# A change to a kernel

A Trainium2 kernel in raw Bass. Each change is traced through the code before it is run; then its result is given, and at the end why.

## The inputs

The reference program's inputs, by name, type and shape:

~~~text
x: float32 [6250, 256]
src: int32 [200000]
dst: int32 [200000]
L0_gnn_W1: float32 [256, 256]
L0_gnn_att_src1: float32 [4, 64]
L0_gnn_att_dst1: float32 [4, 64]
L0_gnn_b1: float32 [256]
L0_gnn_W2: float32 [256, 256]
L0_gnn_att_src2: float32 [1, 256]
L0_gnn_att_dst2: float32 [1, 256]
L0_gnn_b2: float32 [256]
L0_ffn_gate_w: float32 [256, 8]
L0_ffn_gate_b: float32 [8]
L0_ffn_W1: float32 [8, 256, 512]
L0_ffn_b1: float32 [8, 512]
L0_ffn_W2: float32 [8, 512, 256]
L0_ffn_b2: float32 [8, 256]
~~~

## The kernel

This version passes the check below. Parts that the changes do not touch are left out, as marked.

~~~python
import concourse.bass as bass
from concourse import mybir
from contextlib import ExitStack
F32 = mybir.dt.float32
I32 = mybir.dt.int32
BF16 = mybir.dt.bfloat16
U32 = mybir.dt.uint32
ALU = mybir.AluOpType
ACT = mybir.ActivationFunctionType
AX = mybir.AxisListType
RMAX = bass.bass_isa.ReduceOp.max
P = 128
N = 6250
E = 200000
D = 256
HEADS = 4
HID = 512
EXPERTS = 8
NT = -(-N // P)
LAST = N - (NT - 1) * P
W = 128
G = W // P
WINDOWS = -(-E // W)
WROWS = -(-WINDOWS // 16) * 16
# ... lines 25 to 38 stand in the diff
SAFE_SPREAD = 16.0
BIG = 1.0e30
ROUND = float(3 << 22)
LAST_KEY = float(1 << 24)
# ... lines 43 to 45 left out
TAIL = NT - DENSE
# ... lines 47 to 53 left out
    def __init__(self, eng, sem, base=0):
        self.eng, self.sem, self.base, self.n = eng, sem, base, 0
    def then_wait(self, instruction, carrier=None, before=0):
        self.n += 1
        instruction.then_inc(self.sem, 1)
        self.eng.wait_ge(self.sem, self.base + self.n)
        if carrier is not None:
            carrier.after_waits(before)
class Carrier:
    def __init__(self, eng, vector_or_gpsimd, cell, sem):
        self.eng, self.ops, self.cell, self.sem = eng, vector_or_gpsimd, cell, sem
# ... lines 65 to 73 left out
        for way in range(ways):
# ... lines 75 to 77 left out
def number(step):
    return isinstance(step, int)
def early(step):
    return number(step) and step < 2
def build(nc, x, src, dst, w1, a_src1, a_dst1, b1, w2, a_src2, a_dst2, b2,
          gate_w, gate_b, fw1, fb1, fw2, fb2, out):
    with ExitStack() as ctx:
# ... lines 85 to 89 left out
        keep.col = k("col", [P, P], F32)
        keep.minus_node = k("minus_node", [P, 1], F32)
        keep.node = k("node", [P, 1], F32)
# ... lines 93 to 98 left out
        keep.bank = [ctx.enter_context(nc.psum_tensor(f"bank{n}", [P, 512], F32)) for n in range(8)]
        keep.acc = k("acc", [P, NT + 1, D + HEADS], F32)
# ... lines 101 to 106 left out
        keep.table = [dram("table1", [NT * P, D + HEADS], F32), dram("table2", [NT * P, D + 1], F32)]
# ... lines 108 to 110 left out
        keep.back = dram("back", [(2 * TAIL + SLOT_TILES) * P, D], F32)
        keep.expert_row = dram("expert_row", [1, P], I32)
        with ExitStack() as edge_ctx:
            eb = keep.within(edge_ctx)
# ... lines 115 to 120 stand in the diff
            eb.wx = eb.sb("wx", [P, 2, D + 2 * HEADS], F32)
            eb.wx2 = eb.sb("wx2", [P, 2, D + 2], F32)
            eb.seg = eb.sb("seg", [P, NT + 1, HEADS], F32)
            start_phase(nc, keep, eb, x, src, dst, ((w1, a_src1, a_dst1), (w2, a_src2, a_dst2)))
            eb.rows = eb.sb("rows", [P, SETS, ST, D + HEADS], F32)
# ... lines 126 to 148 left out
class Buffers:
# ... lines 150 to 154 left out
    def sb(self, name, shape, dt):
        return self.ctx.enter_context(self.nc.sbuf_tensor(name, shape, dt))
    def sem(self, name):
        self.sems.append(self.nc.alloc_semaphore(name=name))
        return self.sems[-1]
# ... lines 160 to 163 left out
def start_phase(nc, kp, eb, x, src, dst, weights):
    main = E // W
    rest = E - main * W
    rows = WROWS // SPLIT
    R = D + HEADS
    C = D + 2 * HEADS
    SETS = 4
    TURN_2, COPY_2, FOLD_2, KEEP_2 = 1, 2, 3, 4
    COUNT_AT, RANK_AT, ITEMS_AT = 3, 5, 9
    BLOCK_AT = [12 + 35 * blk // 12 for blk in range(BLOCKS)]
    XSETS = 8
# ... lines 175 to 194 stand in the diff
        allowed = b.sb("allowed_pairs", [NT, 1], F32)
# ... lines 196 to 199 left out
        paired = b.sb("paired_to", [NT, 2], F32)
        single_to = b.sb("single_to", [NT, 2], F32)
        place_of = b.sb("low_and_offsets", [NT + 1, 3], F32)
        tile_id = b.sb("tile_id", [NT, 1], F32)
        by_rank = b.sb("tile_by_rank", [NT, NT], F32)
        past = b.sb("item_past", [NT, BLOCKS * P], F32)
# ... lines 206 to 214 stand in the diff
        wt = b.sb("wt", [P, 2, 2, D], F32)
# ... lines 216 to 226 left out
        const_done = b.sem("const_done")
# ... lines 228 to 235 left out
        win_ready = b.sem("win_ready")
        raw_in = [b.sem("raw_in0"), b.sem("raw_in1")]
        val_ready = b.sem("val_ready")
# ... lines 239 to 248 left out
        place_set = b.sem("place_columns_set")
# ... lines 250 to 255 stand in the diff
        w_in = [b.sem(f"w_in{n}") for n in range(2)]
# ... lines 257 to 279 left out
        by_step = lambda a, r: a[0:r, :].rearrange("t (s n) -> t s n", n=ST)
        with nc.Block(no_gpsimd_drain=True) as block:
            @block.gpsimd
            def _(pool):
                done = Done(pool, pool_done)
                done.then_wait(nc.gpsimd.memset(kp.ident[:, :], 0.0))
                nc.gpsimd.affine_select(out=kp.ident[:, :], in_=kp.ident[:, :], compare_op=ALU.not_equal, fill=1.0,
                                        base=0, pattern=[[-1, P]], channel_multiplier=1).then_inc(const_done, 1)
                nc.gpsimd.iota(kp.col[:, :], [[1, P]], base=0, channel_multiplier=0,
                               allow_small_or_imprecise_dtypes=True).then_inc(const_done, 1)
                nc.gpsimd.iota(kp.minus_node[:, :], [[0, 1]], base=0, channel_multiplier=-1,
# ... lines 291 to 300 stand in the diff
                               allow_small_or_imprecise_dtypes=True).then_inc(low_done, 1)
                pool.wait_ge(low_done, 2)
                nc.gpsimd.affine_select(out=low_key[:, 0:NT], in_=low_key[:, 0:NT], compare_op=ALU.not_equal, fill=LAST_KEY,
# ... lines 304 to 322 left out
                nc.gpsimd.affine_select(out=kp.lower[:, :], in_=kp.lower[:, :], compare_op=ALU.is_gt, fill=0.0,
                                        base=0, pattern=[[1, P]], channel_multiplier=-1).then_inc(const_done, 1)
                def gather(blk):
# ... lines 326 to 334 stand in the diff
                for t in range(NT):
                    if t == ITEMS_AT + 1:
                        pool.wait_ge(win_ready, 1)
# ... lines 338 to 345 left out
                def load(t):
                    if t % 2 == 1:
                        return
                    if t >= XSETS:
                        sp.wait_ge(y_ready, min(t - XSETS + 2, NT))
                    pair = t // 2 % (XSETS // 2)
                    if t == NT - 1:
                        sp.dma_start(xt[0:LAST, XSETS, :], x[t * P:N, :]).then_inc(x_in[pair], 16)
                    else:
                        sp.dma_start(xt[:, place(t):place(t) + 2, :],
                                     x[t * P:(t + 2) * P, :].rearrange("(a p) d -> p a d", p=P)).then_inc(x_in[pair], 16)
# ... lines 357 to 398 left out
            def _(dve):
# ... lines 400 to 440 left out
# ... lines 441 to 454 stand in the diff
                    done.then_wait(nc.vector.tensor_single_scalar(half[:, :], half[:, :], ROUND, ALU.add))
# ... lines 456 to 461 stand in the diff
                    done.then_wait(nc.vector.tensor_reduce(most[:, 0:1], less[:, 2, :], AX.X, ALU.add))
                    tt(items_to[:, 1:2], items_to[:, 0:1], length[:, NT:NT + 1], ALU.add)
                    done.then_wait(tt(most[:, 1:2], most[:, 0:1], half[:, NT:NT + 1], ALU.add))
                    done.then_wait(ts(allowed[:, :], items_to[:, 1:2], PAIRED / 2.0 / ST, 0.5 / ST - 0.5, ALU.mult, ALU.add))
                    done.then_wait(nc.vector.tensor_single_scalar(allowed[:, :], allowed[:, :], ROUND, ALU.add))
# ... lines 467 to 472 stand in the diff
                    done.then_wait(nc.vector.tensor_reduce(least[:, 0:1], under[:, :], AX.X, ALU.min))
                    done.then_wait(tt(least[:, 1:2], least[:, 0:1], excess[:, :], ALU.min))
# ... lines 475 to 481 stand in the diff
                    for some, ends in ((slice(0, PAIRED), paired), (slice(PAIRED, ST), single_to)):
                        at, over = by_step(within, NT)[:, :, some], by_step(past, NT)[:, :, some]
                        done.then_wait(ts(over, at, ends[:, 1:2], None, ALU.is_ge))
                        nc.vector.scalar_tensor_tensor(at, at, ends[:, 0:1], over, ALU.is_ge, ALU.subtract
                                                       ).then_inc(within_ready, 1)
                def place_items():
# ... lines 488 to 508 stand in the diff
                    nc.vector.tensor_copy(loc16[:, blk % 2, :], val[:, blk % 2, 1, :]).then_inc(loc_ready, 1)
# ... lines 510 to 533 left out
                for t in range(NT):
# ... lines 535 to 543 left out
                    if t == COUNT_AT:
# ... lines 545 to 550 stand in the diff
                        place_items()
# ... lines 552 to 554 left out
            def _(pe):
# ... lines 556 to 609 left out
                def spread_excess():
                    pe.wait_ge(excess_ready, 1)
# ... lines 612 to 617 stand in the diff
                                         place_of[:, :], start=True, stop=True)
# ... lines 619 to 704 left out
def shift_phase(nc, kp, eb, layer, heads):
    H = heads
    R = D + H
    with ExitStack() as ctx:
# ... lines 709 to 720 left out
        best = b.sb(f"slow_best_{layer}", [P, G * H], F32)
# ... lines 722 to 734 left out
        taken = b.sem(f"slow_taken_{layer}")
# ... lines 736 to 739 left out
        with nc.Block(no_gpsimd_drain=True) as block:
# ... lines 741 to 786 left out
            def _(dve):
# ... lines 788 to 809 left out
                is_wide = dve.value_load(wide[0:1, 0:1], min_val=0, max_val=1)
                with dve.If(is_wide > 0):
                    slow = Done(dve, slow_done)
# ... lines 813 to 821 stand in the diff
                        slow.then_wait(nc.vector.tensor_scalar(pen[:, :, :], pen[:, :, :], -1.0, BIG,
                                                               ALU.add, ALU.mult))
                        dve.wait_ge(row_in, (i + 1) * (16 * G))
                        for g in range(G):
                            for h in range(H):
                                last = nc.vector.tensor_scalar(cand[:, g, h, :], pen[:, g, :],
# ... lines 828 to 844 stand in the diff
                done.then_wait(nc.vector.scalar_tensor_tensor(eb.du[:, 0:NT, H:2 * H], z[:, :, 0:H], SLOPE,
# ... lines 846 to 863 left out
def edge_phase(nc, kp, eb, layer, heads, b1=None, x=None, b2=None, gate_w=None, gate_b=None, clear=None, ffn=None):
    H = heads
    R = D + H
    table = kp.table[layer - 1]
    PIECES = 2
# ... lines 869 to 877 stand in the diff
    SP_AT = DENSE_AT + 6
    CHUNKS = HID // P
    HALF = [range(0, 2), range(2, GROUP)]
    with ExitStack() as ctx:
        b = kp.within(ctx)
        idx = b.sb(f"idx_{layer}", [P, SETS, ST], I32)
        rows = eb.rows
        hit = b.sb(f"hit_{layer}", [P, SETS, ST, P], F32)
        hit_t = b.sb(f"hit_t_{layer}", [P, 2, ST, P], BF16)
# ... lines 887 to 906 left out
        summed = [b.sem(f"rows_summed_{layer}_half{half}") for half in range(2)]
        added = [b.sem(f"sums_added_{layer}_{m}") for m in range(len(UNITS))]
        dense_bank = kp.bank[0]
        weight = kp.bank[0][:, 0:ST * H].rearrange("p (n h) -> p n h", n=ST)
        col = kp.bank[1][:, 0:P]
        du_edge = kp.bank[1][:, P:P + ST * 2 * H].rearrange("p (n c) -> p n c", n=ST)
        du_bank = kp.bank[2]
        side = kp.bank[3]
        du_kept = b.sem(f"du_kept_{layer}")
        sum_bank = kp.bank[4:8]
# ... lines 917 to 936 left out
        else:
# ... lines 938 to 988 left out
# ... lines 989 to 994 stand in the diff
            return LAST_UNITS[half] if is_last(s) else HALVES[half]
        def rides(turn, lag=LAG):
            return not number(turn) or turn >= lag
        def grouped(eng, body, first, groups, ahead=False):
# ... lines 999 to 1017 left out
        with nc.Block(no_gpsimd_drain=True) as block:
            @block.sync
            def _(sp):
                if clear is not None:
                    sp.wait_ge(zeros_ready, 2)
                def load(s, way, turn):
                    if not early(s):
                        sp.wait_ge(gap_ready, s - 1)
                    step_rows = kp.loc_row[bass.ds(s * ST, ST), :]
                    sp.dma_start(loc[:, way, :], step_rows.rearrange("i w -> (i w)").unsqueeze(0).to_broadcast(
                        [P, ST * P])).then_inc(loc_in[way], 16)
                    if clear is not None:
                        sp.dma_start(clear[bass.ds(s * CLEAR, CLEAR), :], zeros[0:CLEAR, :]).then_inc(sent_zeroed, 16)
# ... lines 1031 to 1087 left out
                def store_mid(k):
                    sp.wait_ge(mid_ready, k + 1)
                    sp.dma_start(kp.mid[bass.ds(k * P, P), :], mid[:, :]).then_inc(mid_out, 16)
# ... lines 1091 to 1126 left out
                if first_layer:
                    for k in range(NT - 4, NT):
                        store_table(k)
# ... lines 1130 to 1136 stand in the diff
                    store_mid(NT - 2)
                    store_mid(NT - 1)
# ... lines 1139 to 1303 left out
                    act.wait_ge(kept, NT)
# ... lines 1305 to 1326 stand in the diff
                        if m == 4:
                            pe.wait_ge(added[0], s + 1)
# ... lines 1329 to 1431 left out
                    multiply(NT - 1)
# ... lines 1433 to 1438 stand in the diff
                    some = slice(pair * PAIR, (pair + 1) * PAIR)
                    nc.vector.tensor_tensor(
                        hit[:, way, some, :], col.unsqueeze(1).to_broadcast([P, PAIR, P]),
                        dst_at[:, way, some].unsqueeze(2).to_broadcast([P, PAIR, P]),
                        ALU.is_equal).then_inc(hit_ready, 1)
                def keep_du(s, way, to_here):
                    if early(s):
                        dve.wait_ge(spread, s + 1)
                    else:
                        dve.wait_ge(summed[1], to_here)
                    spread_out = du_bank[:, 0:ST * 6 * H].rearrange("p (n k c) -> p n c k", n=ST, k=3)
                    nc.vector.tensor_reduce(du_edge, spread_out, AX.X, ALU.add).then_inc(du_kept, 1)
                def make_arg(s, way, turn, stage, to_next):
                    a = arg[:, way % 2, :, :]
                    if stage == 0:
                        dve.wait_ge(du_kept, to_next)
# ... lines 1455 to 1463 left out
                def scale_rows(way, piece, to_next):
# ... lines 1465 to 1474 left out
                    nc.vector.tensor_tensor(
                        r, r, weight[:, some, :].unsqueeze(3).to_broadcast([P, PIECE, H, D // H]), ALU.mult
                    ).then_inc(scaled, 1)
# ... lines 1478 to 1483 stand in the diff
                    dve.wait_ge(added[in_order[in_order.index(m) - 1] if m else SUMS - 1], to_here)
                    for half in range(2):
# ... lines 1486 to 1506 left out
                def join_signs(k):
                    dve.wait_ge(exp_ready, k + 1)
                    if not number(k) or k >= 1:
                        dve.wait_ge(product, k)
                    nc.vector.scalar_tensor_tensor(yt[:, :], neg[:, :], -1.0, side[:, 256:256 + D], ALU.add, ALU.add
                                                   ).then_inc(yt_ready, 1)
# ... lines 1513 to 1528 left out
                def norm(k):
                    dve.wait_ge(std_ready, k + 1)
                    nc.vector.reciprocal(rs[:, 1:2], rs[:, 1:2]).then_inc(inverse_ready, 1)
                    dve.wait_ge(inverse_ready, k + 1)
                    dve.wait_ge(y_kept, k)
                    dve.wait_ge(turned, k)
                    nc.vector.tensor_scalar(y[:, :], mid[:, :], mv[:, 0:1], rs[:, 1:2], ALU.subtract, ALU.mult
                                            ).then_inc(turn_ready, 1)
# ... lines 1537 to 1582 left out
                def step(s, way, turn, at=None):
# ... lines 1584 to 1589 left out
                    k = turn - LAG
                    shares = way == 0 and rides(turn)
# ... lines 1592 to 1597 stand in the diff
                            t = tile_at(k)
                        add_sum(way - 1, 0, tiles, to_here)
# ... lines 1600 to 1607 left out
                    if mids:
# ... lines 1609 to 1614 stand in the diff
                        share_out(k, t)
# ... lines 1616 to 1689 left out
                for piece in range(PIECES):
# ... lines 1691 to 1700 stand in the diff
                dve.wait_ge(added[SUMS - 1], STEPS + 1)
# ... lines 1702 to 1715 left out
def expert_phase(nc, kp, fb, fw1, fw2, fb1, fb2):
    X = EXPERTS
# ... lines 1718 to 1745 left out
        left = b.sb("logits_left", [P, TAIL, X], F32)
# ... lines 1747 to 1751 left out
        at = b.sb("slot_at", [P, X, TAIL], F32)
# ... lines 1753 to 1757 left out
        base = b.sb("base", [P, X], F32)
# ... lines 1759 to 1796 left out
                def load(k, way, turn):
                    j, after = way % 2, (way + 7) // 2
                    row = sp.value_load(fb.table_of[0:1, bass.ds(k + T, 1)], min_val=0, max_val=(T - 1) * P)
                    if not early(k):
                        sp.wait_ge(x_turned, k - 1)
                        sp.wait_ge(home_ready, k - 1)
                    if not number(k) or turn * 4 + after < TAIL:
                        sp.wait_ge(second_sent[after % 4], (turn + after // 4 + 1) * 16)
                    sp.dma_start(xe[:, j, :], kp.sent[bass.ds(row, P), :]).then_inc(x_in[j], 16)
# ... lines 1806 to 2078 left out
def combine_phase(nc, kp, fb, out):
    with ExitStack() as ctx:
        b = kp.within(ctx)
        SETS = 7
# ... lines 2083 to 2085 left out
        added = b.sem("first_added")
# ... lines 2087 to 2092 left out
                def load(t, j, turn):
                    if not number(t) or t >= SETS:
                        sp.wait_ge(ready, t - SETS + 1)
                    sp.dma_start(got[0:few(t), j, :, :],
                                 kp.back[bass.ds((2 * t + SLOT_TILES) * P, 2 * few(t)), :].rearrange(
                                     "(p a) d -> p a d", a=2)).then_inc(got_in[j], 16)
# ... lines 2099 to 2147 left out
~~~

## The check

Each version is built for the chip and then run in the instruction-level simulator with its race detector on. The run must end, and the outputs must be finite and agree with the reference within bounds. A version can fail by a data race, a semaphore race, a deadlock, NaN or inf, wrong values, a read of memory that it has not written, or a refusal by the build. The simulator fills memory that was never written with NaN and refuses most reads of bytes that still belong to an earlier tile. The race detector takes semaphore waits and drains, with what follows from them, as order. Queue order serves between TensorE's matmuls and transposes, except in the row-tile case below; on another engine it does not order a compute instruction's write after an earlier compute instruction's read, whatever the distance. It also counts as data races, when nothing orders them, two engines on one PSUM bank and 32-partition quadrant, reads included; two matmuls from different row tiles of one tiling mode into one bank and quadrant; and two Pool instructions in which different Q7 cores both read or both write the same 16 partitions, the cores being counted from each operand's start partition. A wait on an engine's compute instruction covers its earlier compute instructions. Most reads of SBUF or PSUM bytes last written under another tensor's name are refused, padding included.

## Change 1, to the kernel above

~~~diff
--- before.py
+++ after.py
@@ -25,14 +25,21 @@
 ST = 8
 SPLIT = 14
 SETS = 4
-STEPS = -(-(WINDOWS + NT - 1) // (2 * ST)) * 2
+HW = W // 2
+PARTS = -(-E // HW) + NT - 1
+PRO = 3
+PRO_SLOTS = PRO * ST
+MAIN_STEPS = -(-(-(-PARTS // 2) - PRO_SLOTS) // ST)
+STEPS = PRO + MAIN_STEPS
 ITEMS = STEPS * ST
 PAIRED = 6
 UNITS = ((0, 1), (2, 3), (4, 5), (6,), (7,))
 HALVES = ((0, 1), (2, 3, 4))
 LAST_UNITS = ((0,), (3, 4))
 LAST_ITEMS = [n for half in LAST_UNITS for m in half for n in UNITS[m]]
-assert (WINDOWS + NT - 1) * PAIRED // (2 * ST) <= (STEPS - 1) * PAIRED // 2 + 1
+MAIN = (MAIN_STEPS - 1) * ST + len(LAST_ITEMS)
+assert PARTS + 1 <= 2 * (MAIN + PRO_SLOTS)
+assert MAIN * PAIRED // (2 * ST) <= (MAIN_STEPS - 1) * PAIRED // 2 + 1
 BLOCKS = -(-ITEMS // P)
 NOWHERE = 8191
 SLOPE = 0.2
@@ -115,6 +122,7 @@
             eb.src_idx = eb.sb("src_idx", [P, ITEMS, G], I32)
             eb.dst_loc = eb.sb("dst_loc", [P, ITEMS, G], F32)
             eb.tile_of = eb.sb("tile_of", [1, BLOCKS * P], I32)
+            eb.tile_2 = eb.sb("tile_of_second_half", [1, PRO_SLOTS], I32)
             eb.sd = eb.sb("sd", [P, NT, 2 * HEADS], F32)
             eb.du = eb.sb("du", [P, NT + 1, 2 * HEADS], F32)
             eb.du3 = eb.sb("du3", [P, NT + 1, 3, 2 * HEADS], BF16)
@@ -175,20 +183,34 @@
     with ExitStack() as ctx:
         b = kp.within(ctx)
         first = b.sb("first", [rows, SPLIT * W], I32)
-        firstf = b.sb("firstf", [rows, SPLIT], F32)
+        firstf = b.sb("firstf", [rows, 2 * SPLIT], F32)
         pad_src = b.sb("pad_src", [1, WROWS * W - E], I32)
         pad_dst = b.sb("pad_dst", [1, WROWS * W - E], I32)
         low = b.sb("low", [P, NT + 1], F32)
         single = b.sb("single_item", [P, 1], F32)
         single_2 = b.sb("single_item_of_two", [P, ST - PAIRED], F32)
-        below = b.sb("below", [rows, NT + 1, SPLIT], F32)
+        below = b.sb("below", [rows, NT + 1, 2 * SPLIT], F32)
         count = b.sb("count", [rows, NT + 1], F32)
         low_key = b.sb("low_key", [NT, NT + 1], F32)
         start = b.sb("start", [NT, NT + 1], F32)
         length = b.sb("length", [NT, NT + 1], F32)
         half = b.sb("half_length", [NT, NT + 1], F32)
         key = b.sb("key", [NT, NT + 1], F32)
-        less = b.sb("less", [NT, 3, NT], F32)
+        less = b.sb("less", [NT, 4, NT], F32)
+        parts = b.sb("length_in_halves", [NT, NT + 1], F32)
+        up = b.sb("rounds_up", [NT, NT + 1], F32)
+        full = b.sb("full_items", [NT, NT + 1], F32)
+        odd = b.sb("odd_half", [NT, NT + 1], F32)
+        size = b.sb("size_key", [NT, NT + 1], F32)
+        moved = b.sb("items_moved", [NT, NT + 1], F32)
+        too_many = b.sb("too_many", [NT, 1], F32)
+        largest = b.sb("largest_size", [NT, 1], F32)
+        odds = b.sb("odds_in_all", [NT, 1], F32)
+        half_from = b.sb("first_half_of_main", [NT, 1], F32)
+        half_to = b.sb("half_slots_to", [NT, 2, 2], F32)
+        half_place = b.sb("half_slot_place", [NT, 2, 2], F32)
+        half_in = b.sb("half_slot_of", [NT, 2, 2 * PRO_SLOTS], F32)
+        half_past = b.sb("half_slot_past", [NT, 2, 2 * PRO_SLOTS], F32)
         rank = b.sb("rank", [NT, 1], F32)
         items_to = b.sb("items_to", [NT, 2], F32)
         most = b.sb("most_pairs_to", [NT, 2], F32)
@@ -206,9 +228,10 @@
         within = b.sb("item_within", [NT + 1, BLOCKS * P], F32)
         tile_f = b.sb("tile_f", [P, BLOCKS], F32)
         tile_i = b.sb("tile_i", [BLOCKS, P], I32)
-        low_of = b.sb("low_of", [P, BLOCKS], F32)
-        win_f = b.sb("win_f", [P, BLOCKS], F32)
-        win_i = b.sb("win_i", [P, BLOCKS], I32)
+        low_of = b.sb("low_of", [P, BLOCKS + 1], F32)
+        win_f = b.sb("win_f", [P, BLOCKS + 1], F32)
+        win_i = b.sb("win_i", [P, BLOCKS + 1], I32)
+        tile_2f = b.sb("tile_of_second_half_f", [1, PRO_SLOTS], F32)
         raw = b.sb("raw", [P, 2, 2, W], I32)
         val = b.sb("val", [P, 2, 2, W], F32)
         loc16 = b.sb("loc16", [P, 2, W], BF16)
@@ -250,6 +273,7 @@
         excess_ready = b.sem("excess_ready")
         excess_spread = b.sem("excess_spread")
         within_ready = b.sem("within_ready")
+        halves_ready = b.sem("half_slots_ready")
         vec_ready = b.sem("att_rows_ready")
         att_turned = b.sem("att_turned")
         att_ready = b.sem("att_ready")
@@ -291,10 +315,10 @@
                                allow_small_or_imprecise_dtypes=True).then_inc(const_done, 1)
                 nc.gpsimd.iota(low[:, :], [[P, NT + 1]], base=0, channel_multiplier=0,
                                allow_small_or_imprecise_dtypes=True).then_inc(const_done, 1)
-                nc.gpsimd.iota(by_step(within, NT + 1)[:, :, 0:PAIRED], [[PAIRED, BLOCKS * P // ST], [1, PAIRED]], base=0,
+                nc.gpsimd.iota(by_step(within, NT + 1)[:, :, 0:PAIRED], [[PAIRED, BLOCKS * P // ST], [1, PAIRED]], base=-PRO * PAIRED,
                                channel_multiplier=0, allow_small_or_imprecise_dtypes=True).then_inc(const_done, 1)
                 nc.gpsimd.iota(by_step(within, NT + 1)[:, :, PAIRED:ST], [[ST - PAIRED, BLOCKS * P // ST], [1, ST - PAIRED]],
-                               base=0, channel_multiplier=0, allow_small_or_imprecise_dtypes=True).then_inc(const_done, 1)
+                               base=-PRO * (ST - PAIRED), channel_multiplier=0, allow_small_or_imprecise_dtypes=True).then_inc(const_done, 1)
                 nc.gpsimd.iota(low_key[:, 0:NT], [[P, NT]], base=0, channel_multiplier=0,
                                allow_small_or_imprecise_dtypes=True).then_inc(low_done, 1)
                 nc.gpsimd.iota(low_key[:, NT:NT + 1], [[0, 1]], base=0, channel_multiplier=P,
@@ -326,9 +350,17 @@
                     if blk >= 2:
                         pool.wait_ge(val_ready, 2 * (blk - 1))
                     for n, table in enumerate((kp.src_win, kp.dst_win)):
-                        pool.indirect_dma_start(raw[:, blk % 2, n, :], None, table,
-                                                bass.IndirectOffsetOnAxis(win_i[:, blk:blk + 1], 0)).then_inc(
-                                                    raw_in[blk % 2], 16)
+                        if blk == 0:
+                            halves = table.rearrange("a (o b) -> (a o) b", o=2)
+                            for o, c_ in ((0, 0), (1, BLOCKS)):
+                                pool.indirect_dma_start(raw[:, 0, n, o * HW:(o + 1) * HW], None, halves,
+                                                        bass.IndirectOffsetOnAxis(win_i[:, c_:c_ + 1], 0)).then_inc(
+                                                            raw_in[0], 16)
+                        else:
+                            from_half = table.rearrange("a (o b) -> (a o) b", o=2)
+                            pool.indirect_dma_start(raw[:, blk % 2, n, :], None, from_half,
+                                                    bass.IndirectOffsetOnAxis(win_i[:, blk:blk + 1], 0)).then_inc(
+                                                        raw_in[blk % 2], 16)
                 def store(t):
                     pool.wait_ge(kept, t + 1)
                     pool.dma_start(kp.table[0][t * P:(t + 1) * P, :], kp.acc[:, t, 0:R]).then_inc(table_out, 16)
@@ -441,14 +473,28 @@
                 def count_windows():
                     dve.wait_ge(first_in, 16)
                     dve.wait_ge(const_done, 10)
-                    done.then_wait(nc.vector.tensor_copy(firstf[:, :], first[:, ::W]))
-                    done.then_wait(tt(below[:, :, :], firstf[:, :].unsqueeze(1).to_broadcast([rows, NT + 1, SPLIT]),
-                                      low[0:rows, :].unsqueeze(2).to_broadcast([rows, NT + 1, SPLIT]), ALU.is_lt))
+                    done.then_wait(nc.vector.tensor_copy(firstf[:, :], first[:, ::HW]))
+                    done.then_wait(tt(below[:, :, :], firstf[:, :].unsqueeze(1).to_broadcast([rows, NT + 1, 2 * SPLIT]),
+                                      low[0:rows, :].unsqueeze(2).to_broadcast([rows, NT + 1, 2 * SPLIT]), ALU.is_lt))
                     nc.vector.tensor_reduce(count[:, :], below[:, :, :], AX.X, ALU.add).then_inc(count_ready, 1)
                 def rank_tiles():
                     dve.wait_ge(c_ready, 1)
                     done.then_wait(ts(start[:, :], kp.bank[4][0:NT, 0:NT + 1], -1.0, 0.0, ALU.add, ALU.max))
-                    done.then_wait(tt(length[:, :], kp.bank[4][0:NT, 64:64 + NT + 1], start[:, :], ALU.subtract))
+                    ts(up[:, :], low_key[:, :], LAST_KEY, 0.5, ALU.is_ge, ALU.mult)
+                    done.then_wait(tt(parts[:, :], kp.bank[4][0:NT, 64:64 + NT + 1], start[:, :], ALU.subtract))
+                    done.then_wait(nc.vector.scalar_tensor_tensor(full[:, :], parts[:, :], 0.5, up[:, :], ALU.mult, ALU.add))
+                    done.then_wait(ts(full[:, :], full[:, :], -0.25, ROUND, ALU.add, ALU.add))
+                    done.then_wait(nc.vector.tensor_single_scalar(full[:, :], full[:, :], -ROUND, ALU.add))
+                    nc.vector.scalar_tensor_tensor(size[:, 0:NT], full[:, 0:NT], 64.0, kp.col[0:NT, 0:NT], ALU.mult, ALU.add)
+                    nc.vector.scalar_tensor_tensor(size[:, NT:NT + 1], full[:, NT:NT + 1], 64.0, tile_id[:, :],
+                                                   ALU.mult, ALU.add)
+                    nc.vector.tensor_reduce(too_many[:, :], full[:, 0:NT], AX.X, ALU.add)
+                    done.then_wait(nc.vector.scalar_tensor_tensor(odd[:, :], full[:, :], -2.0, parts[:, :], ALU.mult, ALU.add))
+                    nc.vector.tensor_reduce(largest[:, :], size[:, 0:NT], AX.X, ALU.max)
+                    nc.vector.tensor_single_scalar(odd[:, :], odd[:, :], 0.0, ALU.max)
+                    done.then_wait(ts(too_many[:, :], too_many[:, :], -float(MAIN), 0.0, ALU.add, ALU.max))
+                    done.then_wait(ts(moved[:, :], size[:, :], largest[:, :], too_many[:, :], ALU.is_equal, ALU.mult))
+                    done.then_wait(tt(length[:, :], full[:, :], moved[:, :], ALU.subtract))
                     done.then_wait(nc.vector.scalar_tensor_tensor(key[:, :], length[:, :], 8192.0, low_key[:, :],
                                                                   ALU.mult, ALU.add))
                     done.then_wait(ts(half[:, :], length[:, :], 0.5, -0.25, ALU.mult, ALU.add))
@@ -456,6 +502,9 @@
                     done.then_wait(nc.vector.tensor_single_scalar(half[:, :], half[:, :], -ROUND, ALU.add))
                     done.then_wait(ts(less[:, 0, :], key[:, 0:NT], key[:, NT:NT + 1], None, ALU.is_lt))
                     tt(less[:, 1, :], less[:, 0, :], length[:, 0:NT], ALU.mult)
+                    tt(less[:, 3, :], less[:, 0, :], odd[:, 0:NT], ALU.mult)
+                    nc.vector.tensor_reduce(odds[:, :], odd[:, 0:NT], AX.X, ALU.add)
+                    tt(half_from[:, :], start[:, NT:NT + 1], odd[:, NT:NT + 1], ALU.add)
                     done.then_wait(tt(less[:, 2, :], less[:, 0, :], half[:, 0:NT], ALU.mult))
                     nc.vector.tensor_reduce(rank[:, :], less[:, 0, :], AX.X, ALU.add)
                     nc.vector.tensor_reduce(items_to[:, 0:1], less[:, 1, :], AX.X, ALU.add)
@@ -467,6 +516,22 @@
                     done.then_wait(nc.vector.scalar_tensor_tensor(excess[:, :], allowed[:, :], -ROUND, most[:, 1:2],
                                                                   ALU.add, ALU.subtract))
                     ts(excess_diag[:, :], kp.ident[0:NT, 0:NT], excess[:, :], None, ALU.mult).then_inc(excess_ready, 1)
+                def place_halves():
+                    nc.vector.tensor_copy(half_to[:, 1, 0:1], odds[:, :])
+                    nc.vector.scalar_tensor_tensor(half_to[:, 1, 1:2], moved[:, NT:NT + 1], 2.0, odds[:, :], ALU.mult, ALU.add)
+                    nc.vector.scalar_tensor_tensor(half_place[:, 1, 1:2], length[:, NT:NT + 1], 2.0, half_from[:, :],
+                                                   ALU.mult, ALU.add)
+                    done.then_wait(nc.vector.tensor_reduce(half_to[:, 0, 0:1], less[:, 3, :], AX.X, ALU.add))
+                    tt(half_to[:, 0, 1:2], half_to[:, 0, 0:1], odd[:, NT:NT + 1], ALU.add)
+                    tt(half_place[:, 0, 1:2], start[:, NT:NT + 1], half_to[:, 0, 0:1], ALU.subtract)
+                    tt(half_place[:, 1, 1:2], half_place[:, 1, 1:2], odds[:, :], ALU.subtract)
+                    done.then_wait(nc.vector.tensor_copy(half_place[:, :, 0:1],
+                                                         place_of[0:NT, 0:1].unsqueeze(1).to_broadcast([NT, 2, 1])))
+                    at = kp.col[0:NT, 0:2 * PRO_SLOTS]
+                    for kind in range(2):
+                        done.then_wait(ts(half_past[:, kind, :], at, half_to[:, kind, 1:2], None, ALU.is_ge))
+                        nc.vector.scalar_tensor_tensor(half_in[:, kind, :], at, half_to[:, kind, 0:1], half_past[:, kind, :],
+                                                       ALU.is_ge, ALU.subtract).then_inc(halves_ready, 1)
                 def pair_items():
                     dve.wait_ge(excess_spread, 1)
                     done.then_wait(tt(under[:, :], less[:, 0, :], kp.bank[4][0:NT, 128:128 + NT], ALU.mult))
@@ -475,7 +540,8 @@
                     done.then_wait(tt(paired[:, :], most[:, :], least[:, :], ALU.add))
                     done.then_wait(nc.vector.tensor_single_scalar(paired[:, :], paired[:, :], 2.0, ALU.mult))
                     done.then_wait(tt(single_to[:, :], items_to[:, :], paired[:, :], ALU.subtract))
-                    tt(place_of[0:NT, 1:2], start[:, NT:NT + 1], paired[:, 0:1], ALU.subtract).then_inc(within_ready, 1)
+                    nc.vector.scalar_tensor_tensor(place_of[0:NT, 1:2], half_from[:, :], 0.5, paired[:, 0:1],
+                                                   ALU.mult, ALU.subtract).then_inc(within_ready, 1)
                     tt(place_of[0:NT, 2:3], paired[:, 1:2], single_to[:, 0:1], ALU.subtract).then_inc(within_ready, 1)
                     ts(by_rank[:, :], kp.col[0:NT, 0:NT], rank[:, 0:1], tile_id[:, :], ALU.is_equal, ALU.mult
                        ).then_inc(within_ready, 1)
@@ -488,21 +554,39 @@
                     dve.wait_ge(items_placed, 1)
                     placed = kp.bank[5][:, 0:3 * BLOCKS].rearrange("p (b c) -> p b c", c=3)
                     nc.vector.tensor_copy(kp.order[:, :], kp.bank[5][0:1, 64:64 + NT])
-                    done.then_wait(nc.vector.tensor_single_scalar(low_of[:, :], placed[:, :, 0], float(NT * P), ALU.add))
-                    done.then_wait(nc.vector.tensor_copy(win_f[:, :], placed[:, :, 1]))
-                    done.then_wait(nc.vector.scalar_tensor_tensor(win_f[:, :], placed[:, :, 2], single[:, :], win_f[:, :],
-                                                                  ALU.mult, ALU.add))
-                    nc.vector.tensor_single_scalar(tile_f[:, :], low_of[:, :], 1.0 / P, ALU.mult
+                    in_halves = [kp.bank[5][0:PRO_SLOTS, 128 + 2 * o:130 + 2 * o] for o in range(2)]
+                    nc.vector.tensor_single_scalar(low_of[:, 0:BLOCKS], placed[:, :, 0], float(NT * P), ALU.add)
+                    nc.vector.tensor_single_scalar(low_of[:, BLOCKS:BLOCKS + 1], placed[:, 0, 0:1], float(NT * P), ALU.add)
+                    done.then_wait(nc.vector.tensor_copy(win_f[:, 0:BLOCKS], placed[:, :, 1]))
+                    done.then_wait(nc.vector.scalar_tensor_tensor(win_f[:, 0:BLOCKS], placed[:, :, 2], single[:, :],
+                                                                  win_f[:, 0:BLOCKS], ALU.mult, ALU.add))
+                    done.then_wait(ts(win_f[:, 0:BLOCKS], win_f[:, 0:BLOCKS], 2.0, float(2 * WROWS - 2), ALU.mult, ALU.min))
+                    done.then_wait(nc.vector.tensor_single_scalar(win_f[:, BLOCKS:BLOCKS + 1], win_f[:, 0:1], 1.0, ALU.add))
+                    for o, c_ in ((0, 0), (1, BLOCKS)):
+                        nc.vector.tensor_single_scalar(low_of[0:PRO_SLOTS, c_:c_ + 1], in_halves[o][:, 0:1], float(NT * P),
+                                                       ALU.add)
+                        done.then_wait(nc.vector.scalar_tensor_tensor(win_f[0:PRO_SLOTS, c_:c_ + 1], kp.node[0:PRO_SLOTS, :], 2.0,
+                                                                      in_halves[o][:, 1:2], ALU.mult, ALU.add))
+                    done.then_wait(nc.vector.tensor_single_scalar(win_f[0:PRO_SLOTS, BLOCKS:BLOCKS + 1],
+                                                                  win_f[0:PRO_SLOTS, BLOCKS:BLOCKS + 1], 1.0, ALU.add))
+                    nc.vector.tensor_copy(win_i[:, :], win_f[:, :]).then_inc(win_ready, 1)
+                    nc.vector.tensor_single_scalar(tile_f[:, :], low_of[:, 0:BLOCKS], 1.0 / P, ALU.mult
                                                    ).then_inc(tile_ready, 1)
-                    done.then_wait(nc.vector.tensor_single_scalar(win_f[:, :], win_f[:, :], float(WROWS - 1), ALU.min))
-                    nc.vector.tensor_copy(win_i[:, :], win_f[:, :]).then_inc(win_ready, 1)
+                    done.then_wait(ts(tile_2f[:, :], kp.bank[5][0:1, 136:136 + PRO_SLOTS], 1.0 / P, float(NT),
+                                      ALU.mult, ALU.add))
+                    done.then_wait(nc.vector.tensor_copy(eb.tile_2[:, :], tile_2f[:, :]))
                 def plan_block(blk):
-                    dve.wait_ge(raw_in[blk % 2], 32 * (blk // 2 + 1))
+                    dve.wait_ge(raw_in[blk % 2], 32 * (blk // 2 + (1 if blk % 2 else 2)))
                     if blk >= 2:
                         dve.wait_ge(plan_turned, blk - 1)
                     nc.vector.tensor_copy(val[:, blk % 2, 0, :], raw[:, blk % 2, 0, :]).then_inc(val_ready, 1)
-                    ts(val[:, blk % 2, 1, :], raw[:, blk % 2, 1, :], low_of[:, blk:blk + 1], None, ALU.subtract
-                       ).then_inc(val_ready, 1)
+                    if blk == 0:
+                        ts(val[:, 0, 1, 0:HW], raw[:, 0, 1, 0:HW], low_of[:, 0:1], None, ALU.subtract)
+                        ts(val[:, 0, 1, HW:W], raw[:, 0, 1, HW:W], low_of[:, BLOCKS:BLOCKS + 1], None, ALU.subtract
+                           ).then_inc(val_ready, 1)
+                    else:
+                        ts(val[:, blk % 2, 1, :], raw[:, blk % 2, 1, :], low_of[:, blk:blk + 1], None, ALU.subtract
+                           ).then_inc(val_ready, 1)
                     dve.wait_ge(val_ready, 2 * (blk + 1))
                     if blk >= 2:
                         dve.wait_ge(loc_written[blk % 2], 16 * (blk // 2))
@@ -545,6 +629,7 @@
                         count_windows()
                     if t == RANK_AT:
                         rank_tiles()
+                        place_halves()
                     if t == RANK_AT + 1:
                         pair_items()
                     if t == ITEMS_AT:
@@ -612,6 +697,14 @@
                     nc.tensor.matmul(kp.bank[4][0:NT, 128:128 + NT], kp.ones[0:NT, 0:NT], excess_diag[:, :],
                                      start=True, stop=True).then_inc(excess_spread, 1)
                 def place_items():
+                    pe.wait_ge(halves_ready, 2)
+                    for o in range(2):
+                        for kind in range(2):
+                            nc.tensor.matmul(kp.bank[5][0:PRO_SLOTS, 128 + 2 * o:130 + 2 * o], half_in[:, kind, o::2],
+                                             half_place[:, kind, :], start=(kind == 0), stop=(kind == 1))
+                    for kind in range(2):
+                        nc.tensor.matmul(kp.bank[5][0:1, 136:136 + PRO_SLOTS], place_of[0:NT, 0:1], half_in[:, kind, 1::2],
+                                         start=(kind == 0), stop=(kind == 1))
                     pe.wait_ge(within_ready, 5)
                     for blk in range(BLOCKS):
                         nc.tensor.matmul(kp.bank[5][:, 3 * blk:3 * blk + 3], within[:, blk * P:(blk + 1) * P],
@@ -813,9 +906,8 @@
                     nc.vector.memset(eb.seg[:, NT, :], 0.0)
                     nc.vector.tensor_copy(eb.seg[:, 0:NT, 0:H], s_all).then_inc(taken, 1)
                     dve.wait_ge(taken, 1)
-                    with dve.Fori(0, ITEMS) as i:
-                        slow.base, slow.n = i * (1 + 2 * G), 0
-                        t = dve.value_load(eb.tile_of[0:1, bass.ds(i, 1)], min_val=0, max_val=NT)
+                    def widen(i, base, parts):
+                        slow.base, slow.n = base, 0
                         slow.then_wait(nc.vector.tensor_tensor(
                             pen[:, :, :], kp.col[:, :].unsqueeze(1).to_broadcast([P, G, P]),
                             eb.dst_loc[:, i, :].unsqueeze(2).to_broadcast([P, G, P]), ALU.is_equal))
@@ -828,17 +920,20 @@
                                                                row[:, g, D + h:D + h + 1], None, ALU.add)
                         last.then_inc(cand_ready, 1)
                         dve.wait_ge(turned, i + 1)
-                        for g in range(G):
-                            last = nc.vector.tensor_reduce(
-                                best[:, g * H:(g + 1) * H],
-                                kp.bank[g][:, 0:H * P].rearrange("p (h e) -> p h e", h=H), AX.X, ALU.max)
-                            slow.then_wait(last)
-                        for g in range(1, G):
-                            slow.then_wait(nc.vector.tensor_tensor(best[:, 0:H], best[:, 0:H],
-                                                                   best[:, g * H:(g + 1) * H], ALU.max))
-                        nc.vector.tensor_tensor(eb.seg[:, t, 0:H], eb.seg[:, t, 0:H], best[:, 0:H], ALU.max
-                                                ).then_inc(taken, 1)
+                        for n, (tiles, at) in enumerate(parts):
+                            t = dve.value_load(tiles[0:1, bass.ds(i, 1)], min_val=0, max_val=NT)
+                            slow.then_wait(nc.vector.tensor_reduce(
+                                best[:, 0:H], kp.bank[0][:, 0:H * P].rearrange("p (h e) -> p h e", h=H)[:, :, at], AX.X, ALU.max))
+                            grown = nc.vector.tensor_tensor(eb.seg[:, t, 0:H], eb.seg[:, t, 0:H], best[:, 0:H], ALU.max)
+                            if n + 1 < len(parts):
+                                slow.then_wait(grown)
+                            else:
+                                grown.then_inc(taken, 1)
                         dve.wait_ge(taken, i + 2)
+                    with dve.Fori(0, PRO_SLOTS) as i:
+                        widen(i, i * 5, ((eb.tile_of, slice(0, HW)), (eb.tile_2, slice(HW, W))))
+                    with dve.Fori(PRO_SLOTS, ITEMS) as i:
+                        widen(i, i * 3 + 2 * PRO_SLOTS, ((eb.tile_of, slice(0, W)),))
                 dve.wait_ge(dve_done, done.n)
                 done.then_wait(nc.vector.tensor_copy(eb.du[:, 0:NT, 0:H], d_all))
                 done.then_wait(nc.vector.tensor_tensor(z[:, :, 0:H], eb.seg[:, 0:NT, 0:H], d_all, ALU.add))
@@ -869,9 +964,9 @@
     PIECE = ST // PIECES
     PAIR = 2
     SUMS = len(UNITS)
-    LAG = 4
+    LAG = 3
     PEELED = LAG + 1
-    PER_TURN = N // (STEPS // SETS)
+    PER_TURN = N // -(-STEPS // SETS)
     first_layer = layer == 1
     DENSE_AT = SETS * (GROUP + LAG) + 2
     PER_GROUP = EXPERTS * SETS
@@ -989,6 +1084,21 @@
             gate_arg = b.sem("dense_gate_arg_ready")
             gate_exp = b.sem("dense_gate_exp_ready")
             share_set = b.sem("dense_share_set")
+        split_sums = 2 * ST
+        pro_summed = b.sem(f"half_sums_summed_{layer}")
+        pro_added = b.sem(f"half_sums_added_{layer}")
+        def is_split(s):
+            return number(s) and s < PRO
+        def sum_signal(s, u):
+            half, left = u // (split_sums // 2), u % (split_sums // 2)
+            if left == split_sums // 2 - 1:
+                return summed[half], s + 1
+            return pro_summed, s * (split_sums - 2) + u - half + 1
+        def add_signal(s, u):
+            m = u - (split_sums - SUMS)
+            if m >= 0:
+                return added[m], s + (2 if m == SUMS - 1 else 1)
+            return pro_added, s * (split_sums - SUMS) + u + 1
         def is_last(s):
             return number(s) and s == STEPS - 1
         def units_of(s, half):
@@ -1130,7 +1240,6 @@
                     sp.wait_ge(table_out, 16 * NT)
                     sp.wait_ge(x_copied, 16 * (N // PER_TURN + 1))
                 else:
-                    store_mid(NT - 4)
                     load_x(NT - 2)
                     store_mid(NT - 3)
                     load_x(NT - 1)
@@ -1305,22 +1414,49 @@
             @block.tensor
             def _(pe):
                 t_regs = [pe.alloc_register(f"pe_tile{m}_{layer}") for m in range(ST)]
+                u_regs = [pe.alloc_register(f"pe_second_tile{m}_{layer}") for m in range(ST)]
                 def spread_du(s, way):
                     pe.load(t_regs, eb.tile_of[0:1, bass.ds(s * ST, ST)])
+                    if is_split(s):
+                        pe.load(u_regs, eb.tile_2[0:1, s * ST:(s + 1) * ST])
                     pe.wait_ge(hit_t_ready, s + 1)
                     if not number(s) or s >= 1:
                         pe.wait_ge(du_kept, s)
                     for n in range(ST):
+                        if is_split(s):
+                            for o, regs in enumerate((t_regs, u_regs)):
+                                t = pe.snap(regs[n], min_val=0, max_val=NT)
+                                some = slice(o * HW, (o + 1) * HW)
+                                last = nc.tensor.matmul(du_bank[some, n * 6 * H:(n + 1) * 6 * H],
+                                                        hit_t[:, way % 2, n, some], eb.du3[:, t, :, 0:2 * H],
+                                                        start=True, stop=True)
+                            continue
                         t = pe.snap(t_regs[n], min_val=0, max_val=NT)
                         last = nc.tensor.matmul(du_bank[:, n * 6 * H:(n + 1) * 6 * H],
                                                 hit_t[:, way % 2, n, :], eb.du3[:, t, :, 0:2 * H],
                                                 start=True, stop=True)
                     if early(s):
                         last.then_inc(spread, 1)
+                def sum_halves(s, way, half, before):
+                    for u in range(half * ST, (half + 1) * ST):
+                        n, o = u // 2, u % 2
+                        if s * split_sums + u >= 4:
+                            back = s * split_sums + u - 4
+                            pe.wait_ge(*add_signal(back // split_sums, back % split_sums))
+                        some = slice(o * HW, (o + 1) * HW)
+                        nc.tensor.matmul(sum_bank[u % 4][:, 0:R], hit[some, way, n, :], rows[some, way, n, 0:R],
+                                         start=True, stop=True).then_inc(sum_signal(s, u)[0], 1)
+                    if half == 0 and before is not None:
+                        before[1]()
                 def sum_rows(s, way, half, before=None):
                     pe.wait_ge(scaled, s * PIECES + half + 1)
                     if not first_layer:
                         pe.wait_ge(ones_set, s + 1)
+                    if is_split(s):
+                        sum_halves(s, way, half, before)
+                        return
+                    if number(s) and s == PRO and half == 0:
+                        pe.wait_ge(*add_signal(PRO - 1, split_sums - 1))
                     for m in units_of(s, half):
                         if before is not None and m in before:
                             before[m]()
@@ -1433,6 +1569,7 @@
             @block.vector
             def _(dve):
                 t_regs = [dve.alloc_register(f"dve_tile{m}_{layer}") for m in range(ST)]
+                u_regs = [dve.alloc_register(f"dve_second_tile{m}_{layer}") for m in range(ST)]
                 def make_hit(way, pair):
                     if not first_layer:
                         return
@@ -1478,6 +1615,19 @@
                 def tiles_of(s):
                     dve.load(t_regs, eb.tile_of[0:1, bass.ds(s * ST, ST)])
                     return [dve.snap(t_regs[unit[0]], min_val=0, max_val=NT) for unit in UNITS]
+                def half_tiles_of(s):
+                    dve.load(t_regs, eb.tile_of[0:1, s * ST:(s + 1) * ST])
+                    dve.load(u_regs, eb.tile_2[0:1, s * ST:(s + 1) * ST])
+                    return [dve.snap((t_regs, u_regs)[u % 2][u // 2], min_val=0, max_val=NT) for u in range(split_sums)]
+                def add_halves(s, us, tiles):
+                    for u in us:
+                        if u >= 1:
+                            dve.wait_ge(*add_signal(s, u - 1))
+                        else:
+                            dve.wait_ge(added[SUMS - 1], s + 1)
+                        dve.wait_ge(*sum_signal(s, u))
+                        nc.vector.tensor_tensor(kp.acc[:, tiles[u], 0:R], kp.acc[:, tiles[u], 0:R], sum_bank[u % 4][:, 0:R],
+                                                ALU.add).then_inc(add_signal(s, u)[0], 1)
                 def add_sum(way, m, tiles, to_here, units=HALVES, waits_met=False):
                     t = tiles[m]
                     in_order = units[0] + units[1]
@@ -1592,6 +1742,11 @@
                     joins = first_layer and way == 2 and rides(turn)
                     mids = not first_layer and way == 1 and rides(turn)
                     norms = not first_layer and way == 2 and rides(turn)
+                    halves = follows and is_split(s - 1)
+                    if halves:
+                        half_tiles = half_tiles_of(s - 1)
+                        add_halves(s - 1, range(0, 4), half_tiles)
+                    follows = follows and not halves
                     if follows:
                         tiles = tiles_of(s - 1)
                         if shares:
@@ -1609,6 +1764,8 @@
                         end_mid(k)
                     if norms:
                         dve.wait_ge(std_ready, k + 1)
+                    if halves:
+                        add_halves(s - 1, range(4, split_sums), half_tiles)
                     if follows:
                         add_sum(way - 1, 1, tiles, to_here)
                     if shares and first_layer:
@@ -1691,10 +1848,8 @@
                     scale_rows(0, piece, 1)
                 if first_layer:
                     steps(dve, STEPS, step, SETS, peeled=PEELED)
-                    join_signs(NT - 3)
                 else:
                     grouped(dve, step, DENSE_AT, GROUPS)
-                    norm(NT - 3)
                 tiles = tiles_of(STEPS - 1)
                 for m in LAST_UNITS[0] + LAST_UNITS[1]:
                     add_sum((STEPS - 1) % SETS, m, tiles, STEPS, LAST_UNITS)
~~~

### Trace

1. Hunks in order.
 - Constants: `HW`, `PARTS`, `PRO`, `MAIN_STEPS`, `STEPS`, `MAIN`, two asserts.
 - `eb.tile_2`; start-phase buffers `firstf`, `below`, `less`, new [NT, …] tensors, `low_of`/`win_f`/`win_i` one column wider; semaphore `halves_ready`.
 - `within` iotas based at -18 and -6. `gather` reads 64-wide rows.
 - `rank_tiles`, new `place_halves`, `pair_items`, item placement and `plan_block` on DVE; new matmuls in bank 5.
 - `widen` in the slow path.
 - Edge phase: `LAG`, `PER_TURN`, signal helpers, a removed `store_mid(NT - 4)`, split `spread_du`, `sum_halves` in banks 4 to 7, `add_halves`, removed `join_signs(NT - 3)` and `norm(NT - 3)`.

2. Constants. NT=49, WINDOWS=1563, WROWS=1568. PARTS=3125+48=3173. MAIN_STEPS=ceil((1587-24)/8)=196, STEPS=199 (was 202), ITEMS=1592, BLOCKS=13. `LAST_ITEMS` is [0,1,6,7], so MAIN=195*8+4=1564. The asserts give 3174<=3176 and 586<=586. Both hold.

3. Counting halves. `first[:, ::HW]` of 14*128 columns gives 28, which matches `firstf` and `below`. `below` grows by 50*14*4=2800 bytes, and the other additions are a few KiB. The total cannot be formed.

4. Same-engine order in `rank_tiles`. `up` has no wait, but the wait on `parts` covers it before `full` reads it. `size` and `too_many` are covered by the wait on `odd`. `largest` and the in-place `odd` are covered by the wait on `too_many`. `moved` then reads settled values. Closed by `done.then_wait(ts(too_many...`.

5. Values. x-0.25+ROUND floors parts/2, and `up` makes the last tile round up. Its -1 in `odd` becomes 0 through `ALU.max`. Half slots used are odds+2*moved. When items exceed 1564 this is at most 3174-3128=46 of 48. Otherwise it is at most 48 odds. It fits.

6. `place_halves`. `half_place[:, 1, 1:2]` is written, then the wait on `half_to[:, 0, 0:1]` covers it before the in-place subtract. Is `place_of[0:NT, 0:1]` written by then? Its writer is left out. No Pool wait stands between `rank_tiles` and PE's old read under `within_ready`, so the earlier `const_done` wait probably covers both. Nothing printed contradicts that.

7. Bank 5. `half_in[:, kind, o::2]` is [49, 24] and `half_place` is [49, 2], giving 24 partitions by 2 columns. Columns 128-131 and 136-159 miss 0-38 and 64-112. Each group finishes its kind 0 and kind 1 before the next start=True. The Trainium skill's PSUM page says such a start clears the bits, not the data, of the bank and quadrant, so finished groups keep their values. All have K=49 or 50, so the rows lie in one half of the array. `pe.wait_ge(halves_ready, 2)` covers the earlier DVE writes too.

8. Window numbers. Slot j=2i+o needs start+j-half_to. The code forms 2*node plus `start - half_to`, and adds 1 for column BLOCKS. Moved halves start at half_from+2*length-odds, again plus j. The main items use half_from*0.5 and double later. Clamp 3134 plus 128 elements ends exactly at row 3136 of 64. Negative values of items 0 to 23 are overwritten in both columns before `win_i` is formed.

9. Indirect gather. Is a 128-wide destination legal against 64-wide rows? The index scales by 64 and the run continues into the next row, inside the table. The builder's treatment is not printed, so this stays a risk without a finding. Counts: block 0 has four DMAs, 64, and DVE waits 32*2. Block 2 waits 96, block 1 waits 32, block 3 waits 64. Later gathers of a parity are held by `val_ready`, so no increments mix.

10. `plan_block(0)`. The copy and the second subtract increment `val_ready` to 2, and the first subtract is covered by the second. `tile_2` is read in a later block and written under its own name; unused slots hold NT=49, within `acc` and `seg`.

11. Slow path. One-part trips have three `slow` waits, two-part trips five. At i=24 the second base is 72+48=120=24*5. `taken` rises once per trip and the last wait is i+2. The tile reload per part and the waited `grown` close a possible same-tile hazard on `seg`.

12. `spread_du`. K=128, M=64, outputs on partitions 0:64 or 64:128 of bank 2: column tiles, not row tiles. Every result is start=True with nothing accumulated, and the quadrants are disjoint.

13. `sum_halves`. Even u uses rows 0-63, odd u rows 64-127. Bank u%4 keeps parity, so one bank sees one row tile. u waits for the add of u-4. For s=0, u=4 waits `pro_added` 1; u=15 waits add 11, which is `added[0]` 1. For s=1, u=0 waits add (0,12), `added[1]` 1. `sum_signal` gives 1..7, `summed[0]`, 8..14, `summed[1]`; s=1 begins at 15. All consistent.

14. Return to whole units. At s=3 PE waits `added[4]`>=4, which add (2,15) supplies since that semaphore starts one ahead, as the final wait STEPS+1 shows. Different row tiles in one bank are separated by this wait.

15. Deadlock between DVE and PE? DVE adds 0 to 3, then other work, then 4 to 15. PE needs only adds 0 to 3 to reach u=7 and then `before[1]()`. PE's u=15 needs add 11. If `keep_du(2)`, which waits `summed[1]`, stood before adds 4 to 15, it would hang. Its call is left out; the printed place of the second add group precedes the later part of the step.

16. Lag. Formerly turns 0 to 50 had ways 0 and 1, and way 2 ended at turn 49. k reached 46 for way 0 and 45 for way 2, hence the trailing `join_signs(46)`. Now turn 49 has ways 0, 1 and 2, step 198 included, and k=49-3=46 for all three. The removed join and norm are therefore made in the loop. `store_mid(45)` fits a way-2 store of turn-LAG-1. `PER_TURN` is 125 before and after. The other engines' loops are left out.

17. Registers. `u_regs` adds eight on PE and DVE per layer, with sixteen snaps in a step. The limit is not stated, so nothing follows.

18. Weighing. No printed line shows a race or a wrong value. The riskiest new access is the reuse of `sum_bank` by opposite row halves and then by whole rows. It is closed by the u-4 wait, the fixed parity and `pe.wait_ge(*add_signal(PRO - 1, split_sums - 1))`. Remaining risk lies in the unseen `keep_du` position, the wide gather and the unprinted lag users. The forecast is a pass.

Verdict before the run: it passes the check (chance of passing: 69 in 100).

### Result

The version was refused by the build.

~~~text
AssertionError: matmul with a register-addressed operand needs every operand at partition 0; out starts at partition 64
  line 136, in build: edge_phase(nc, keep, eb, 1, HEADS, b1=b1, x=x)
  line 1414, in edge_phase: @block.tensor
  line 1548, in _: spread_du(0, 0)
  line 1430, in spread_du: last = nc.tensor.matmul(du_bank[some, n * 6 * H:(n + 1) * 6 * H],
~~~

## Trying a fix

The build refuses a matmul that has a register-addressed operand when any operand starts off partition 0. In `spread_du(0, 0)`, `t` comes from `pe.snap`, so `eb.du3[:, t, :, 0:2 * H]` is addressed by register. For `o = 1`, `some` is `slice(64, 128)`, and the new `du_bank[some, ...]` starts at partition 64. Step 12 checked the column tiles but missed this build rule. A repair must put the second tile's values on partitions 64 to 127 through an output starting at 0. Writing all 128 partitions from `u_regs` first, then overwriting 0 to 63 from `t_regs`, does so without more PSUM columns or masks. `sum_halves` also starts at partition 64, but its split steps have numeric `s`, and its printed operands involve no snapped tile.

~~~diff
--- before.py
+++ after.py
@@ -1425,7 +1425,6 @@
                     for n in range(ST):
                         if is_split(s):
-                            for o, regs in enumerate((t_regs, u_regs)):
+                            for regs, some in ((u_regs, slice(0, P)), (t_regs, slice(0, HW))):
                                 t = pe.snap(regs[n], min_val=0, max_val=NT)
-                                some = slice(o * HW, (o + 1) * HW)
                                 last = nc.tensor.matmul(du_bank[some, n * 6 * H:(n + 1) * 6 * H],
                                                         hit_t[:, way % 2, n, some], eb.du3[:, t, :, 0:2 * H],
~~~

Both outputs now start at partition 0. The two writes use K=128, hence one row tile, and queue order keeps the overwrite second. Its `start=True` replaces partitions 0 to 63 and leaves the upper data alone. The last matmul still raises `spread`, so no count moves, and no space is added. The refusal came before any run, so the unseen `keep_du` place, the wide gather and other lag users may still hide a second fault; a pass is somewhat likelier than not. Chance of passing: 62 in 100.

The patched version failed with a data race.

~~~text
RaceCondition: Single-core race (core 0)
READ(node) without proper synchronization with prior op WRITE(node) which is Pool instruction #19, but this READ is only synchronized with Pool instructions through #18.
Prior Instruction I-73 :  PL Iota out=[dt.float32@node_set:[[1, 128], [1, 1]]] pattern=[[0, 1]] base=0 channel_multiplier=1  update:S[const_done]++1
Current Instruction I-629 : DVE TensorScalarPtr out=[dt.float32@win_f_set:[[14, 24], [1, 1]]] in=[dt.float32@node_set:[[1, 24], [1, 1]], 2, dt.float32@bank5_set+129:[[512, 24], [1, 1]]] op0=AluOpType.mult reverse0=False op1=AluOpType.add reverse1=False apply_transpose=False is_tensor_scalar_addr=False is_scalar_tensor_tensor=True is_tensor_tensor_scan=False negate_second_output=False  update:S[plan_dve_done]++1
~~~

### A second try, on top of the first

The first fault is gone: the build completes, and the run shows a second fault that the refusal hid. DVE instruction I-629 is the new half-slot `scalar_tensor_tensor` into `win_f[0:PRO_SLOTS, ...]`. It reads `kp.node`, written by Pool iota I-73, Pool instruction #19, while DVE is ordered only through #18. The printed `dve.wait_ge(const_done, 10)` therefore does not cover that iota. A repair can use a higher count, which rests on left-out lines, or an operand already covered. `kp.minus_node` holds minus the partition number, and its iota raises the third `const_done` increment, so the count of 10 covers it. Multiplying it by -2.0 gives the same `2 * node` exactly. No other printed line of the change reads `kp.node`.

~~~diff
--- before.py
+++ after.py
@@ -566,5 +566,5 @@
                         nc.vector.tensor_single_scalar(low_of[0:PRO_SLOTS, c_:c_ + 1], in_halves[o][:, 0:1], float(NT * P),
                                                        ALU.add)
-                        done.then_wait(nc.vector.scalar_tensor_tensor(win_f[0:PRO_SLOTS, c_:c_ + 1], kp.node[0:PRO_SLOTS, :], 2.0,
+                        done.then_wait(nc.vector.scalar_tensor_tensor(win_f[0:PRO_SLOTS, c_:c_ + 1], kp.minus_node[0:PRO_SLOTS, :], -2.0,
                                                                       in_halves[o][:, 1:2], ALU.mult, ALU.add))
                     done.then_wait(nc.vector.tensor_single_scalar(win_f[0:PRO_SLOTS, BLOCKS:BLOCKS + 1],
~~~

The read now falls on a constant finished before the wait that `count_windows` already makes, and the window numbers stay the same, from 0 to 46 plus the offset. No count, semaphore or buffer changes. The detector stopped at the item placement, so the two-DMA gathers, the edge phase's unseen `keep_du` order and the shorter lag have not been seen to run. The race itself should be gone; a third fault remains possible. Chance of passing: 66 in 100.

The patched version passed the check.

The run confirms that the refusal and the race are both gone and that the change works as a whole in the check; the patched version was not run on a chip. It cures both faults and adds no wait. Each second-tile matmul now also writes partitions 0 to 63, which the next one overwrites. The first try's "must" was too strong: by the message, a matmul whose second tile had first been copied to a fixed buffer would have no register-addressed operand, so this rule would not tie its output to partition 0. The wide gather and the shorter lag passed too, though no run tested them alone.

## Why change 1 failed

The rule that decides the first fault is the builder's own, stated in its message: a register-addressed operand anywhere in a matmul ties every operand of it to partition 0. The whole-item branch was protected because its output, `du_bank[:, ...]`, starts there, as its other operands do.

The second fault follows the detector's rule that a wait for a count covers only the instructions up to the counted one. Before the change, `count_windows` waited for ten increments of `const_done`, and the printed lines that place items did not read `kp.node`.

On a chip. The build refuses this version, so no program exists and nothing reaches a chip.

The trace in hindsight. Step 12 stopped short. It noted outputs on "partitions 0:64 or 64:128" and asked only about column tiles, quadrants and accumulation. It did not combine that with `t = pe.snap(...)` two lines higher. Step 17 met the same snaps and weighed only their number. Trying o=1 in the first trip sets a register-addressed operand beside a shifted output, so step 18 should have listed this matmul among the risks.

Step 8 missed the second fault. It checked the arithmetic of `2*node` and did not ask which wait orders the Pool iota before the new read. The printed wait, `dve.wait_ge(const_done, 10)`, names a count, while the writer of `kp.node` is left out, so the order was open. Step 6 raised that very question for `place_of`; the same question was due here. The patched version reads `kp.minus_node`, whose iota is printed and comes early enough.

To carry over. When a change slices a matmul's output or operands to start above partition 0, check whether any operand of that matmul is addressed by a register value. This builder, by its message, then requires every operand at partition 0. When a change reads an existing constant that another engine writes, also check that the waits already there, with what follows from them, reach as far as its writer.
